# A change to a kernel

A Trainium2 kernel in raw Bass. Each change is traced through the code before it is run; then its result is given, and at the end why.

## The inputs

The reference program's inputs, by name, type and shape:

~~~text
x: float32 [4, 128, 128]
ctx_1024: float32 [4, 2048, 128]
L0_xattn_Wq: float32 [128, 128]
L0_xattn_Wk: float32 [128, 128]
L0_xattn_Wv: float32 [128, 128]
L0_xattn_Wp: float32 [128, 128]
L0_xattn_bp: float32 [128]
L0_attn_w_tor: float32 [128, 128]
L0_attn_b_tor: float32 [128]
L0_attn_in_proj_w: float32 [384, 128]
L0_attn_in_proj_b: float32 [384]
L0_attn_out_w: float32 [128, 128]
L0_attn_out_b: float32 [128]
L0_ffn_scores: float32 [512, 8]
L0_ffn_expert_weights: float32 [512, 2]
L0_ffn_expert_indices: int32 [512, 2]
L0_ffn_w1: float32 [8, 128, 512]
L0_ffn_w2: float32 [8, 512, 128]
L0_ffn_bias: float32 [128]
~~~

## The kernel

This version passes the check below. Parts that the changes do not touch are left out, as marked.

~~~python
from contextlib import ExitStack
import concourse.bass as bass
from concourse import mybir
ALU = mybir.AluOpType
ACT = mybir.ActivationFunctionType
AX = mybir.AxisListType
F32 = mybir.dt.float32
I32 = mybir.dt.int32
BF16 = mybir.dt.bfloat16
def perceiver_layer(nc, x, ctxT, w_cross, w_self, cols, in_bias, rows, exp_idx, exp_wt, w1, w2, out):
    S, B, D = x.shape
    XH, DK = 2, D // 2
    H, HD = 16, D // 16
    E, FF = w1.shape[1:]
    FC = FF // 128
# ... lines 16 to 25 stand in the diff
    FOLD_BANK = [0, 3]
    KQ_BANK = [1, 2]
    XNT_BANK = 5
    WQKV_BANK = 4
    VP_BANK = [0, 3]
    SCORE_BANK = [6, 5, 1, 2]
    PROBT_BANK = SCORE_BANK
# ... lines 33 to 58 stand in the diff
        def sem(name):
            return ctx.enter_context(nc.semaphore(name))
        bank = [ctx.enter_context(nc.psum_tensor(f"bank{i}", [128, 512], F32)) for i in range(8)]
        x_sb = sb("x_sb", [128, S, D])
        ctx_sb = sb("ctx_sb", [128, S, B])
        wc_sb = sb("wc_sb", [128, 4, D])
        ws_sb = sb("ws_sb", [128, 5, D])
        btor_sb = sb("btor_sb", [128, 1])
# ... lines 67 to 71 left out
        ident = sb("ident", [128, 128])
# ... lines 73 to 76 left out
        kq_sb = sb("kq_sb", [128, S, XH, B])
# ... lines 78 to 81 left out
        warm = sb("warm", [128, 512], mybir.dt.bfloat16)
# ... lines 83 to 92 left out
        xnT = [sb(f"xnT{i}", [128, S, B]) for i in range(3)]
        xbp = sb("xbp", [128, S, D])
        nscore = sb("nscore", [128, S, XH, B])
        nmax = sb("nmax", [128, S, XH])
        prob = sb("prob", [128, S, XH, B])
        psum_row = sb("psum_row", [128, S, XH])
        rsum = sb("rsum", [128, S, XH])
        probT = sb("probT", [128, S, XH, B])
# ... lines 101 to 115 left out
        oT = sb("oT", [128, S, B])
# ... lines 117 to 120 left out
        ident_b = sb("ident_b", [128, 128], BF16)
        picked = sb("picked", [128, S + 1, E], BF16)
# ... lines 123 to 141 stand in the diff
        acc = sb("acc", [128, 2, S, D])
        hidr = hid[:, :, :, 0:CAP]
        res = acc[:, 0]
        names = """x_in ctx_in wc_in ws_in rows_in bias_in route_in warm_done ones_done bqkv_z ident_done ident_z
        mask_z mask_done tor_z tor_done half_done stats_done mv_done ve_done rstd_done xn_done xnT_ps xnT_done
        fold_ps fold_done kq_ps kq_done vp_ps vp_done wqkv_ps wqkv_done bqkv_ps bqkv_done
        xbp_done score_ps score_done exp_done rsum_done probT_ps probT_done xo_ps x1a_done x1_done x1b_done
        qkv_ps qkv_done qk_done qk_pool sc0_done sc_done scm_done scd_done expd_done exps_done expr_done pn_done
        pv_done pv_pool pv2_done oT_ps oT_done so_ps x2_done x2b_done h_ps h_done y_ps acc_done
        picked_z picked_done tri_done onesb_done identb_done gatehi_done gater_done gatemid_done gater2_done gate3_done split_hi split_r split_mid split_lo yshi_done ysr_done ysmid_done yslo_done rank_ps most_ps code_done most_done slot_done take_done owner_z owner_done sgate_ps sgates_done sgate_done turn_ps turn_done
# ... lines 152 to 158 left out
        def _(sp):
# ... lines 160 to 162 left out
            sp.dma_start(idx_sb[:], exp_idx).then_inc(s["route_in"], 16)
            sp.dma_start(wt_sb[:], exp_wt).then_inc(s["route_in"], 16)
            sp.dma_start(btor_sb[:], cols).then_inc(s["bias_in"], 16)
            sp.wait_ge(s["bqkv_z"], 1)
            sp.dma_start(bqkv[32:33, :], in_bias).then_inc(s["bias_in"], 16)
            sp.dma_start(row_sb[:], rows.rearrange("(o r) d -> o r d", o=1).to_broadcast([128, 3, D])).then_inc(s["rows_in"], 16)
            for p in range(E // 2):
                sp.dma_start(w1_sb[:, 2 * p:2 * p + 2], w1[:, 2 * p:2 * p + 2]).then_inc(w1_in[p], 16)
                sp.dma_start(w2_sb[:, 2 * p:2 * p + 2], w2[:, 2 * p:2 * p + 2]).then_inc(w2_in[p], 16)
            sp.wait_ge(s["most_done"], 1)
# ... lines 173 to 181 stand in the diff
                    sp.dma_start(out[t], acc[:, (E - 1) % 2, t]).then_inc(s["out_done"], 16)
            sp.wait_ge(s["out_done"], 16 * S)
        @block.gpsimd
        def _(pool):
            g = nc.gpsimd
            g.memset(bqkv[:], 0.0).then_inc(s["bqkv_z"], 1)
            g.memset(ident[:], 0.0).then_inc(s["ident_z"], 1)
            pool.wait_ge(s["ident_z"], 1)
            g.affine_select(out=ident[:], in_=ident[:], compare_op=ALU.not_equal, fill=1.0, base=0,
                            pattern=[[-1, 128]], channel_multiplier=1).then_inc(s["ident_done"], 1)
            g.memset(ones[:], 1.0).then_inc(s["ones_done"], 1)
            pool.wait_ge(s["ident_done"], 1)
            g.tensor_copy(ident_b[:], ident[:]).then_inc(s["identb_done"], 1)
            g.memset(half[:], -0.5).then_inc(s["half_done"], 1)
            g.memset(ones_b[:], 1.0).then_inc(s["onesb_done"], 1)
            pool.wait_ge(s["onesb_done"], 1)
            g.affine_select(out=tri_b[:], in_=ones_b[:], compare_op=ALU.is_gt, fill=0.0, base=0,
# ... lines 199 to 206 stand in the diff
                g.tensor_tensor(rstd[0][:, 2 * i:2 * i + 2], var_eps[0][:, 2 * i:2 * i + 2], half[:, 0:2], ALU.pow).then_inc(s["rstd_done"], 1)
            pool.wait_ge(s["route_in"], 32)
            g.tensor_copy(idx_f[:], idx_sb[:]).then_inc(s["idx_done"], 1)
            g.memset(mask[:], 0.0).then_inc(s["mask_z"], 1)
# ... lines 211 to 216 stand in the diff
                            ALU.add).then_inc(s["xbp_done"], 1)
            g.memset(tor[:], 0.0).then_inc(s["tor_z"], 1)
# ... lines 219 to 225 left out
            for j in range(TOPK):
                g.tensor_tensor(pick_w[:, j], pick[:, j], wt_sb[:, :, j:j + 1].to_broadcast([128, S, E]), ALU.mult).then_inc(s["pickw_done"], 1)
            pool.wait_ge(s["pickw_done"], TOPK)
            g.tensor_tensor(gate[:], pick_w[:, 0], pick_w[:, 1], ALU.add).then_inc(s["gate_done"], 1)
            pool.wait_ge(s["gate_done"], 1)
            g.tensor_copy(gate3[:, :, 0], gate[:]).then_inc(s["gatehi_done"], 1)
            pool.wait_ge(s["gatehi_done"], 1)
            g.tensor_tensor(gate_r[:, 0], gate[:], gate3[:, :, 0], ALU.subtract).then_inc(s["gater_done"], 1)
            pool.wait_ge(s["gater_done"], 1)
            g.tensor_copy(gate3[:, :, 1], gate_r[:, 0]).then_inc(s["gatemid_done"], 1)
            pool.wait_ge(s["gatemid_done"], 1)
# ... lines 237 to 249 stand in the diff
            g.tensor_tensor(x1b[:], x1[:], row_sb[:, 1, :].rearrange("p (o d) -> p o d", o=1).to_broadcast([128, S, D]),
                            ALU.add).then_inc(s["x1b_done"], 1)
            t = S - 1
            pool.wait_ge(s["qkv_done"], S)
            g.tensor_tensor(qk[:, 0:t, t], qkv[:, 0:t, 0], qkv[:, t:t + 1, 1].to_broadcast([128, t, D]), ALU.mult).then_inc(s["qk_pool"], 1)
            t = S - 1
            pool.wait_ge(s["pn_done"], 2)
            g.tensor_tensor(pv[:, t].rearrange("p k (h d) -> p k h d", d=HD),
                            pn[:, t].rearrange("p k (h o) -> p k h o", o=1).to_broadcast([128, S, H, HD]),
# ... lines 259 to 265 left out
        def _(act):
            a = nc.scalar
            act.dma_start(wc_sb[:], w_cross).then_inc(s["wc_in"], 16)
            a.preload_act_table(ACT.Exp)
            for h in range(XH):
                act.wait_ge(s["fold_ps"], h + 1)
                for n in range(2):
                    a.activation(fold_sb[:, n, h], bank[FOLD_BANK[h]][:, n * D:(n + 1) * D], ACT.Copy).then_inc(s["fold_done"], 1)
            for h in range(XH):
                act.wait_ge(s["kq_ps"], h + 1)
                a.activation(kq_sb[:, :, h, :], bank[KQ_BANK[h]][:].rearrange("p (s k) -> p s k", s=S), ACT.Copy,
                             scale=-float(DK) ** -0.5).then_inc(s["kq_done"], 1)
# ... lines 278 to 327 stand in the diff
            with act.If_lt(fullest, LIMIT + 1):
                def gelu(e):
                    if e >= 2:
                        act.wait_ge(s["yT_ps"], e - 1)
                    for c in range(2):
# ... lines 333 to 357 stand in the diff
                    a.activation(xnT[2][:, t], bank[XNT2_BANK[t]][:, 0:B], ACT.Copy).then_inc(s["xnT_done"], 1)
                for e in range(E):
                    if e >= 2:
                        act.wait_ge(s["y_ps"], S * (e - 1))
                    for c in range(FC):
                        act.wait_ge(s["h_ps"], FC * e + c + 1)
                        a.activation(hid[:, e % 2, c], bank[H_BANK[c]][:], ACT.Gelu).then_inc(s["h_done"], 1)
        @block.vector
        def _(dve):
            v = nc.vector
            def normalise(n, t, done_stats, done_mv, ve):
                dve.wait_ge(s["stats_done"], done_stats)
# ... lines 370 to 375 stand in the diff
            for t in range(S):
                normalise(0, t, t + 1, None, None)
            dve.wait_ge(s["mv_done"], S)
            v.tensor_scalar(var_eps[0][:], mv[0][:, :, 1], EPS, None, ALU.add).then_inc(s["ve_done"], 1)
            for t in range(S):
                dve.wait_ge(s["rstd_done"], t // 2 + 1)
                v.tensor_scalar(xn[0][:, t], x_sb[:, t], mv[0][:, t, 0:1], rstd[0][:, t:t + 1], ALU.subtract,
                                ALU.mult).then_inc(s["xn_done"], 1)
            dve.wait_ge(s["xnT_ps"], S)
            v.tensor_copy(xnT[0][:].rearrange("p s b -> p (s b)"), bank[XNT_BANK][:]).then_inc(s["xnT_done"], 1)
# ... lines 386 to 393 left out
            v.tensor_tensor(picked[:, 0:S], pick[:, 0], pick[:, 1], ALU.max).then_inc(s["picked_done"], 1)
            dve.wait_ge(s["mask_done"], 1)
            for t in range(S):
                dve.wait_ge(s["score_ps"], t + 1)
                for h in range(XH):
                    v.tensor_tensor_reduce(out=nscore[:, t, h], in0=bank[SCORE_BANK[t]][:, h * B:(h + 1) * B], in1=mask[:, h],
                                           scale=1.0, scalar=3.0e38, op0=ALU.add, op1=ALU.min,
# ... lines 401 to 421 stand in the diff
            def residual_a(t):
                dve.wait_ge(s["rsum_done"], t + 1)
                dve.wait_ge(s["xo_ps"], t + 1)
                v.scalar_tensor_tensor(out=x1a[:, t], in0=bank[XO_BANK[t]][:, 0:D], scalar=rsum[:, t, 0:1], in1=xbp[:, t],
                                       op0=ALU.mult, op1=ALU.add).then_inc(s["x1a_done"], 1)
            def residual_b(t):
                dve.wait_ge(s["x1a_done"], t + 1)
                v.scalar_tensor_tensor(out=x1[:, t], in0=bank[XO_BANK[t]][:, D:2 * D], scalar=rsum[:, t, 1:2],
                                       in1=x1a[:, t], op0=ALU.mult, op1=ALU.add).then_inc(s["x1_done"], 1)
# ... lines 431 to 450 left out
            def head_sums(t):
                dve.wait_ge(s["qk_done"], 2 * t if t == S - 1 else 2 * t + 1)
                v.tensor_reduce(sc0[:, t, 0:t + 1], qk[:, t, 0:t + 1].rearrange("p k (h d) -> p k h d", d=HD), AX.X,
                                ALU.add).then_inc(s["sc0_done"], 1)
                if t:
                    if t == S - 1:
                        dve.wait_ge(s["qk_pool"], 1)
                    v.tensor_reduce(sc0[:, 0:t, t], qk[:, 0:t, t].rearrange("p q (h d) -> p q h d", d=HD), AX.X,
                                    ALU.add).then_inc(s["sc0_done"], 1)
            dve.wait_ge(s["rows_in"], 16)
            dve.wait_ge(s["xbp_done"], 1)
# ... lines 462 to 467 stand in the diff
                    residual_a(w)
                if w:
                    norm_eps(1, w - 1)
                if w < S:
                    residual_b(w)
                    norm_stats(1, x1, "x1_done", w)
# ... lines 474 to 480 stand in the diff
            head_sums(S - 1)
            def wide(ap):
                return ap.rearrange("p q (o h) -> p q o h", o=1).to_broadcast([128, 2, S, H])
            def halves(step):
                for i in range(2):
                    step(i, slice(2 * i, 2 * i + 2))
# ... lines 487 to 498 left out
            def exp_sum(i, q):
                dve.wait_ge(s["expd_done"], i + 1)
                v.tensor_reduce(exps[:, q], expd[:, q].rearrange("p q k h -> p q h k"), AX.X, ALU.add).then_inc(s["exps_done"], 1)
# ... lines 502 to 504 left out
            def probabilities(i, q):
                dve.wait_ge(s["expr_done"], i + 1)
# ... lines 507 to 513 stand in the diff
                dve.wait_ge(s["pn_done"], q // 2 + 1)
                v.tensor_tensor(pv[:, q].rearrange("p k (h d) -> p k h d", d=HD),
                                pn[:, q].rearrange("p k (h o) -> p k h o", o=1).to_broadcast([128, S, H, HD]),
                                qkv[:, :, 2].rearrange("p k (h d) -> p k h d", d=HD), ALU.mult).then_inc(s["pv_done"], 1)
# ... lines 518 to 536 left out
                v.tensor_tensor(xn3[:, t, 2], xn3_r[:, t], xn3[:, t, 1], ALU.subtract).then_inc(s["split_lo"], 1)
            for w in range(S + 3):
# ... lines 539 to 549 left out
                    norm_stats(2, x2, "x2_done", w)
                if 0 < w <= S:
# ... lines 552 to 562 stand in the diff
            with dve.If_lt(fullest, LIMIT + 1):
                for n in (0, 2):
                    lo, hi = 3 * n * CAP, min(3 * (n + 1) * CAP, SLOTS)
                    dve.wait_ge(s["xg_ps"], n + 1)
                    v.tensor_copy(xg[:, lo:hi], bank[GATHER_BANK[n]][:, 0:hi - lo]).then_inc(s["xg_done"], 1)
# ... lines 568 to 590 stand in the diff
                    v.tensor_tensor(res[:, t], bank[SUM_BANK[t]][:, 0:D], x2b[:, t], ALU.add).then_inc(s["res_done"], 1)
            with dve.Else():
                dve.wait_ge(s["gate_done"], 1)
                dve.wait_ge(s["x2b_done"], 1)
                for e in range(E):
                    for t in range(S):
# ... lines 597 to 599 left out
                        v.scalar_tensor_tensor(out=acc[:, e % 2, t], in0=bank[Y_BANK[t]][:, 0:D],
                                               scalar=gate[:, t, e:e + 1], in1=acc[:, (e - 1) % 2, t] if e else x2b[:, t],
                                               op0=ALU.mult, op1=ALU.add).then_inc(s["acc_done"], 1)
        @block.tensor
        def _(pe):
            mm, tr = nc.tensor.matmul, nc.tensor.transpose
            zero = nc.const_aps.tensor(0.0, [128, 512], F32)
# ... lines 607 to 614 stand in the diff
            for h in range(XH):
                r = slice(h * DK, (h + 1) * DK)
                for n in range(2):
                    last = mm(bank[FOLD_BANK[h]][:, n * D:(n + 1) * D], wc_sb[r, 1 + n, :], wc_sb[r, 3 * n, :], start=True, stop=True)
                last.then_inc(s["fold_ps"], 1)
            def keys(h):
                pe.wait_ge(s["fold_done"], 2 * h + 1)
                mm(bank[KQ_BANK[h]][:], fold_sb[:, 0, h], ctx_sb[:].rearrange("p s k -> p (s k)"), start=True, stop=True).then_inc(s["kq_ps"], 1)
            def values(p):
                for t in (2 * p, 2 * p + 1):
                    last = mm(bank[VP_BANK[p]][:, t % 2 * 256:t % 2 * 256 + 256], ctx_sb[:, t], fold_sb[:, 1].rearrange("p h d -> p (h d)"),
                              start=True, stop=True)
                last.then_inc(s["vp_ps"], 1)
# ... lines 628 to 630 left out
            pe.wait_ge(s["ident_done"], 1)
            for t in range(S):
                pe.wait_ge(s["xn_done"], t + 1)
                last = tr(bank[XNT_BANK][:, t * B:(t + 1) * B], xn[0][:, t], ident[:])
            last.then_inc(s["xnT_ps"], S)
# ... lines 636 to 648 stand in the diff
            for t in range(S):
                last = mm(bank[RANK_BANK][:, (t + 1) * E:(S + 1) * E], ones_b[:],
                          picked[:, t:t + 1].to_broadcast([128, S - t, E]), start=False, stop=(t == S - 1))
            last.then_inc(s["rank_ps"], 1)
            def probs_turned(t):
                pe.wait_ge(s["score_done"], XH * (t + 1))
                for h in range(XH):
                    pe.wait_ge(s["exp_done"], XH * t + h + 1)
                    last = tr(bank[PROBT_BANK[t]][:, h * B:(h + 1) * B], prob[:, t, h], ident[:])
                last.then_inc(s["probT_ps"], 1)
            def probs_out(t):
                pe.wait_ge(s["probT_done"], t + 1)
                pe.wait_ge(s["vp_done"], 2)
                for h in range(XH):
# ... lines 663 to 672 stand in the diff
                probs_turned(t)
# ... lines 674 to 679 stand in the diff
            def bias_1(t):
                if t == 0:
                    pe.wait_ge(s["ones_done"], 1)
                    pe.wait_ge(s["bqkv_done"], 1)
                elif t < S - 1:
                    pe.wait_ge(s["x1_done"], t + 2)
                else:
                    pe.wait_ge(s["xnT_done"], 1 + 1)
                mm(bank[QKV_BANK[t]][:, 0:3 * D], ones[:], bqkv[:], start=True, stop=False)
            def project(t):
# ... lines 690 to 716 stand in the diff
                    pe.wait_ge(s["pv_done"], q + 1)
# ... lines 718 to 721 left out
                for k, term in enumerate(terms):
                    last = mm(bank[OT_BANK[q]][:, 0:B], term, ident[:], start=(k == 0), stop=(k == len(terms) - 1))
                last.then_inc(s["oT_ps"], 1)
            def through_out_w(q):
                pe.wait_ge(s["oT_done"], q + 1)
                mm(bank[SO_BANK[q]][:, 0:D], oT[:, q], ws_sb[:, 4], start=True, stop=True).then_inc(s["so_ps"], 1)
            for q in range(S):
                summed(q)
# ... lines 730 to 762 stand in the diff
                        pe.wait_ge(s["xg_done"], 2 if e >= 6 else 1)
                    for c in range(FC):
                        if e and c % 2 == 0:
                            pe.wait_ge(s["hr_done"], 2 * (e - 1) + c // 2 + 1)
                        last = mm(bank[HR_BANK[c // 2]][:, c % 2 * CAP:(c % 2 + 1) * CAP], w1_sb[:, e, c * 128:(c + 1) * 128],
                                  xg[:, e * CAP:(e + 1) * CAP], start=True, stop=True)
                        if c % 2:
                            last.then_inc(s["hr_ps"], 1)
                def expert_out(e):
                    pe.wait_ge(w2_in[e // 2], 16)
                    pe.wait_ge(s["hr_done"], 2 * (e + 1))
                    if e:
                        pe.wait_ge(s["yT_done"], e)
                    for c in range(FC):
                        last = mm(bank[YT_BANK][:, 0:CAP], w2_sb[:, e, c], hidr[:, e % 2, c], start=(c == 0), stop=(c == FC - 1))
# ... lines 778 to 815 stand in the diff
                    pe.wait_ge(s["xn_done"], 2 * S + t + 1)
# ... lines 817 to 822 stand in the diff
                        if e:
                            pe.wait_ge(s["h_done"], FC * (e - 1) + c + 1)
                        mm(bank[H_BANK[c]][:], w1_sb[:, e, c * 128:(c + 1) * 128], xnT[2][:].rearrange("p s b -> p (s b)"),
                           start=True, stop=True).then_inc(s["h_ps"], 1)
                def expert_out(e):
                    pe.wait_ge(w2_in[e // 2], 16)
                    pe.wait_ge(s["h_done"], FC * (e + 1))
                    for t in range(S):
                        if e:
                            pe.wait_ge(s["acc_done"], S * (e - 1) + t + 1)
                        for c in range(FC):
                            last = mm(bank[Y_BANK[t]][:, 0:D], hid[:, e % 2, c, t * B:(t + 1) * B], w2_sb[:, e, c],
                                      start=(c == 0), stop=(c == FC - 1))
                        last.then_inc(s["y_ps"], 1)
# ... lines 837 to 842 left out
def kernel(x, ctx_1024, L0_xattn_Wq, L0_xattn_Wk, L0_xattn_Wv, L0_xattn_Wp, L0_xattn_bp, L0_attn_w_tor, L0_attn_b_tor,
# ... lines 844 to 849 left out
    A = np.asarray
    c = np.ascontiguousarray
    S, B, D = A(x).shape
    E, _, FF = A(L0_ffn_w1).shape
# ... lines 854 to 874 left out
~~~

## The check

Each version is built for the chip and then run in the instruction-level simulator with its race detector on. The run must end, and the outputs must be finite and agree with the reference within bounds. A version can fail by a data race, a semaphore race, a deadlock, NaN or inf, wrong values, a read of memory that it has not written, or a refusal by the build. The simulator fills memory that was never written with NaN and refuses most reads of bytes that still belong to an earlier tile. The race detector takes semaphore waits and drains, with what follows from them, as order. Queue order serves between TensorE's matmuls and transposes, except in the row-tile case below; on another engine it does not order a compute instruction's write after an earlier compute instruction's read, whatever the distance. It also counts as data races, when nothing orders them, two engines on one PSUM bank and 32-partition quadrant, reads included; two matmuls from different row tiles of one tiling mode into one bank and quadrant; and two Pool instructions in which different Q7 cores both read or both write the same 16 partitions, the cores being counted from each operand's start partition. A wait on an engine's compute instruction covers its earlier compute instructions. Most reads of SBUF or PSUM bytes last written under another tensor's name are refused, padding included.

## Change 1, to the kernel above

~~~diff
--- before.py
+++ after.py
@@ -16,10 +16,11 @@
     TOPK = 2
     UNPAIRED = 2
     QSCALE = float(HD) ** -0.5
-    CAP = 144
+    CHUNK = 128
+    CAP = CHUNK + CHUNK // E
     SLOTS = E * CAP
     LIMIT = CAP
-    SC = SLOTS // 128
+    SC = SLOTS // CHUNK
     CODE = 4096.0
     BIG = 1.0e13
     EPS = 1e-5
@@ -33,26 +34,25 @@
     XO_BANK = [0, 3, 6, 5]
     XNT1_BANK = [1, 2, 0, 3]
     QKV_BANK = [4, 6, 5, 1]
-    OT_BANK = [2, 0, 3, 4]
-    SO_BANK = [6, 5, 1, 2]
+    OT_BANK = [2, 3, 4, 5]
+    SO_BANK = [6, 1, 2, 3]
     RANK_BANK = 7
-    TURN_BANK = 7
+    TURN_BANK = [7, 0]
     GATE_BANK = 6
-    GATHER_BANK = [0, 3, 4]
-    HR_BANK = [5, 6]
+    GATHER_BANK = [0, 4, 5]
+    HR_BANK = [6, 1]
     YT_BANK = 7
-    YS_BANK = 1
-    SUM_BANK = [0, 3, 4, 2]
+    YS_BANK = [2] * (SC - 1) + [6]
+    SUM_BANK = [0, 4, 5, 3]
     GATE_AFTER = SO_BANK.index(GATE_BANK) + 1
     XNT2_BANK = [0, 3, 4, 6]
     WARM_BANK = 7
     H_BANK = [7, 5, 1, 2]
     Y_BANK = [0, 3, 4, 6]
-    TAKEN = [0, 4, 4, 4, 4, 4, 4]
-    TURNS = [2, 4]
-    W0, W1, W2, W3, W4, W5, W6 = 2, 0, 0, 10, 1, 1, 0
+    TURNS = 3
+    W0, W1, W2, W3, W4, W5 = [512, 512, 64], 0, 0, 2, 2, 1
     def last_expert(k):
-        return ((k + 1) * 128 - 1) // CAP
+        return min(k, E - 1)
     with ExitStack() as ctx:
         def sb(name, shape, dt=F32):
             return ctx.enter_context(nc.sbuf_tensor(name, shape, dt))
@@ -123,19 +123,19 @@
         code0 = sb("code0", [128, S, E])
         code = sb("code", [128, S, E], BF16)
         most = sb("most", [128, 1], I32)
-        slot_no = sb("slot_no", [128, CAP], BF16)
-        take = sb("take", [128, S, SLOTS], BF16)
+        slot_no = sb("slot_no", [128, CAP, E], BF16)
+        take = sb("take", [128, S, CAP, E], BF16)
         takeT = sb("takeT", [128, SC, S * B], BF16)
-        owner = sb("owner", [128, SC, E])
+        owner = sb("owner", [128, E])
         gate3 = sb("gate3", [128, S, 3, E], BF16)
         gate_r = sb("gate_r", [128, 2, S, E])
-        slot_gates = sb("slot_gates", [128, SC, 3, E])
+        shared = sb("shared", [128, 3, E])
         slot_gate = sb("slot_gate", [128, SC])
         xn3 = sb("xn3", [128, S, 3, D], BF16)
         xn3_r = sb("xn3_r", [128, S, D])
         ysr = sb("ysr", [128, 2, D])
         xg = sb("xg", [128, SLOTS])
-        yT = sb("yT", [128, SLOTS])
+        yT = sb("yT", [128, CAP, E])
         ys = sb("ys", [128, 2, D])
         ys3 = sb("ys3", [128, 2, 3, D], BF16)
         hid = sb("hid", [128, 2, FC, S * B])
@@ -173,9 +173,9 @@
             fullest = sp.alloc_register("fullest_for_sp")
             sp.reg_load(fullest, most[0:1, 0:1])
             with sp.If_lt(fullest, LIMIT + 1):
-                for t in range(S):
-                    sp.wait_ge(s["res_done"], t + 1)
-                    sp.dma_start(out[t], res[:, t]).then_inc(s["out_done"], 16)
+                for t in (0, 2):
+                    sp.wait_ge(s["res_done"], t + 2)
+                    sp.dma_start(out[t:t + 2].rearrange("s b d -> b s d"), res[:, t:t + 2]).then_inc(s["out_done"], 32)
             with sp.Else():
                 for t in range(S):
                     sp.wait_ge(s["acc_done"], S * (E - 1) + t + 1)
@@ -199,8 +199,6 @@
                             pattern=[[1, 128]], channel_multiplier=-1).then_inc(s["tri_done"], 1)
             g.iota(iota_e[:], pattern=[[1, E]], base=0, channel_multiplier=0,
                    allow_small_or_imprecise_dtypes=True).then_inc(s["iota_done"], 1)
-            g.iota(slot_no[:], pattern=[[1, CAP]], base=0, channel_multiplier=0,
-                   allow_small_or_imprecise_dtypes=True).then_inc(s["slot_done"], 1)
             pool.wait_ge(s["half_done"], 1)
             pool.wait_ge(s["ve_done"], 1)
             for i in range(2):
@@ -211,6 +209,8 @@
             pool.wait_ge(s["mask_z"], 1)
             g.affine_select(out=mask[:], in_=mask[:], compare_op=ALU.is_ge, fill=BIG, base=0,
                             pattern=[[0, XH], [-1, B]], channel_multiplier=1).then_inc(s["mask_done"], 1)
+            g.iota(slot_no[:], pattern=[[1, CAP], [0, E]], base=0, channel_multiplier=0,
+                   allow_small_or_imprecise_dtypes=True).then_inc(s["slot_done"], 1)
             pool.wait_ge(s["x_in"], 16)
             pool.wait_ge(s["rows_in"], 16)
             g.tensor_tensor(xbp[:], x_sb[:], row_sb[:, 0, :].rearrange("p (o d) -> p o d", o=1).to_broadcast([128, S, D]),
@@ -237,13 +237,6 @@
             g.tensor_tensor(gate_r[:, 1], gate_r[:, 0], gate3[:, :, 1], ALU.subtract).then_inc(s["gater2_done"], 1)
             pool.wait_ge(s["gater2_done"], 1)
             g.tensor_copy(gate3[:, :, 2], gate_r[:, 1]).then_inc(s["gate3_done"], 1)
-            g.memset(owner[:], 1.0).then_inc(s["owner_z"], 1)
-            pool.wait_ge(s["owner_z"], 1)
-            g.affine_select(out=owner[:], in_=owner[:], compare_op=ALU.is_ge, fill=0.0, base=0,
-                            pattern=[[128, SC], [-CAP, E]], channel_multiplier=1).then_inc(s["owner_z"], 1)
-            pool.wait_ge(s["owner_z"], 2)
-            g.affine_select(out=owner[:], in_=owner[:], compare_op=ALU.is_ge, fill=0.0, base=CAP - 1,
-                            pattern=[[-128, SC], [CAP, E]], channel_multiplier=-1).then_inc(s["owner_done"], 1)
             for t in range(S):
                 pool.wait_ge(s["ve_done"], 2 + t)
                 g.tensor_tensor(rstd[1][:, t:t + 1], var_eps[1][:, t:t + 1], half[:, 0:1], ALU.pow).then_inc(s["rstd_done"], 1)
@@ -278,50 +271,47 @@
             for p in range(2):
                 act.wait_ge(s["vp_ps"], p + 1)
                 a.activation(vp_sb[:, 2 * p:2 * p + 2].rearrange("p s h d -> p (s h d)"), bank[VP_BANK[p]][:], ACT.Copy).then_inc(s["vp_done"], 1)
-            for t in range(S):
-                for h in range(XH):
-                    act.wait_ge(s["score_done"], XH * t + h + 1)
-                    a.activation(prob[:, t, h], nscore[:, t, h], ACT.Exp, bias=nmax[:, t, h:h + 1], scale=-1.0,
-                                 accum_out=psum_row[:, t, h:h + 1]).then_inc(s["exp_done"], 1)
-                if t >= 1:
-                    act.wait_ge(s["probT_ps"], t)
-                    a.activation(probT[:, t - 1].rearrange("p h k -> p (h k)"),
-                                 bank[PROBT_BANK[t - 1]][:, 0:XH * B], ACT.Copy).then_inc(s["probT_done"], 1)
-            t = S - 1
-            act.wait_ge(s["probT_ps"], S)
-            a.activation(probT[:, t].rearrange("p h k -> p (h k)"), bank[PROBT_BANK[t]][:, 0:XH * B],
-                         ACT.Copy).then_inc(s["probT_done"], 1)
+            def exponential(t, h):
+                act.wait_ge(s["score_done"], XH * t + h + 1)
+                a.activation(prob[:, t, h], nscore[:, t, h], ACT.Exp, bias=nmax[:, t, h:h + 1], scale=-1.0,
+                             accum_out=psum_row[:, t, h:h + 1]).then_inc(s["exp_done"], 1)
+            def probs_by_key(t):
+                act.wait_ge(s["probT_ps"], t + 1)
+                a.activation(probT[:, t].rearrange("p h k -> p (h k)"), bank[PROBT_BANK[t]][:, 0:XH * B],
+                             ACT.Copy).then_inc(s["probT_done"], 1)
+            for t in range(S):
+                exponential(t, 0)
+                if t:
+                    probs_by_key(t - 1)
+                exponential(t, 1)
+            probs_by_key(S - 1)
             act.wait_ge(s["bqkv_ps"], 1)
             a.activation(bqkv[0:1, :], bank[WQKV_BANK][0:1, 0:3 * D], ACT.Copy).then_inc(s["bqkv_done"], 1)
             def turned(k):
                 act.wait_ge(s["turn_ps"], k + 1)
-                a.activation(takeT[:, k], bank[TURN_BANK][:], ACT.Copy).then_inc(s["turn_done"], 1)
+                a.activation(takeT[:, k], bank[TURN_BANK[k % 2]][:], ACT.Copy).then_inc(s["turn_done"], 1)
             for t in range(S):
                 act.wait_ge(s["xnT_ps"], S + t + 1)
                 a.activation(xnT[1][:, t], bank[XNT1_BANK[t]][:, 0:B], ACT.Copy).then_inc(s["xnT_done"], 1)
-                if t < TURNS[0]:
-                    turned(t)
                 act.wait_ge(s["qkv_ps"], t + 1)
                 a.activation(qkv[:, t].rearrange("p a d -> p (a d)"), bank[QKV_BANK[t]][:, 0:3 * D], ACT.Copy).then_inc(s["qkv_done"], 1)
-            for k in range(TURNS[0], TURNS[1]):
+            for k in range(TURNS):
                 turned(k)
             for i in range(2):
                 act.wait_ge(s["scd_done"], i + 1)
                 a.activation(expd[:, 2 * i:2 * i + 2].rearrange("p q k h -> p (q k h)"),
                              scd[:, 2 * i:2 * i + 2].rearrange("p q k h -> p (q k h)"), ACT.Exp).then_inc(s["expd_done"], 1)
-            a.preload_act_table(ACT.Gelu)
+            for k in range(TURNS, SC):
+                turned(k)
             for t in range(S):
                 act.wait_ge(s["oT_ps"], t + 1)
                 a.activation(oT[:, t], bank[OT_BANK[t]][:, 0:B], ACT.Copy).then_inc(s["oT_done"], 1)
-            k = TURNS[1]
-            for t in range(S):
-                while k < SC - S + t + 1:
-                    turned(k)
-                    k += 1
+            for t in range(S):
                 act.wait_ge(s["xn_done"], 2 * S + t + 1)
                 a.activation(xn3[:, t, 0], xn[2][:, t], ACT.Copy).then_inc(s["split_hi"], 1)
                 act.wait_ge(s["split_r"], t + 1)
                 a.activation(xn3[:, t, 1], xn3_r[:, t], ACT.Copy).then_inc(s["split_mid"], 1)
+            a.preload_act_table(ACT.Gelu)
             act.wait_ge(s["most_done"], 1)
             fullest = act.alloc_register("fullest_for_act")
             act.reg_load(fullest, most[0:1, 0:1])
@@ -333,25 +323,26 @@
                         act.wait_ge(s["hr_ps"], 2 * e + c + 1)
                         a.activation(hidr[:, e % 2, 2 * c:2 * c + 2], bank[HR_BANK[c]][:, 0:2 * CAP].rearrange("p (c n) -> p c n", c=2),
                                      ACT.Gelu).then_inc(s["hr_done"], 1)
-                def parts(k):
+                def part_hi(k):
                     if k >= 2:
                         act.wait_ge(s["scatter_done"], k - 1)
                     act.wait_ge(s["ys_done"], k + 1)
                     a.activation(ys3[:, k % 2, 0], ys[:, k % 2], ACT.Copy).then_inc(s["yshi_done"], 1)
+                def part_mid(k):
                     act.wait_ge(s["ysr_done"], k + 1)
                     a.activation(ys3[:, k % 2, 1], ysr[:, k % 2], ACT.Copy).then_inc(s["ysmid_done"], 1)
                 act.wait_ge(s["xg_ps"], 2)
                 a.activation(xg[:, 3 * CAP:6 * CAP], bank[GATHER_BANK[1]][:, 0:3 * CAP], ACT.Copy).then_inc(s["xg_act"], 1)
-                k = 0
-                for e in range(E + 1):
-                    if e < E:
-                        gelu(e)
-                    while k < SC and last_expert(k) < e - 1:
-                        parts(k)
-                        k += 1
-                while k < SC:
-                    parts(k)
-                    k += 1
+                for e in range(E):
+                    gelu(e)
+                    if e >= 2:
+                        part_hi(e - 2)
+                        part_mid(e - 2)
+                part_hi(SC - 3)
+                part_mid(SC - 3)
+                for step in (part_hi, part_mid):
+                    step(SC - 2)
+                    step(SC - 1)
             with act.Else():
                 for t in range(S):
                     act.wait_ge(s["xnT_ps"], 2 * S + t + 1)
@@ -370,6 +361,8 @@
                 v.bn_aggr(mv[n][:, t], stats[n][:, t]).then_inc(s["mv_done"], 1)
             v.memset(warm[:], 0.0).then_inc(s["warm_done"], 1)
             v.memset(picked[:], 0.0).then_inc(s["picked_z"], 1)
+            dve.wait_ge(s["ident_done"], 1)
+            v.tensor_reduce(owner[:], ident[:].rearrange("p (n e) -> p e n", e=E), AX.X, ALU.add).then_inc(s["owner_done"], 1)
             dve.wait_ge(s["x_in"], 16)
             for t in range(S):
                 v.bn_stats(stats[0][:, t], x_sb[:, t]).then_inc(s["stats_done"], 1)
@@ -401,21 +394,19 @@
                                            accum_out=nmax[:, t, h:h + 1]).then_inc(s["score_done"], 1)
             dve.wait_ge(s["wqkv_ps"], 1)
             v.tensor_copy(wqkv_sb[:].rearrange("p a d -> p (a d)"), bank[WQKV_BANK][:, 0:3 * D]).then_inc(s["wqkv_done"], 1)
-            dve.wait_ge(s["rank_ps"], 1)
-            v.scalar_tensor_tensor(out=code0[:], in0=picked[:, 0:S], scalar=-CODE,
-                                   in1=bank[RANK_BANK][:, 0:S * E].rearrange("p (t e) -> p t e", e=E),
-                                   op0=ALU.mult, op1=ALU.add).then_inc(s["code_done"], 1)
-            v.tensor_reduce(most[:], bank[RANK_BANK][:, S * E:(S + 1) * E], AX.X, ALU.max).then_inc(s["most_done"], 1)
-            dve.wait_ge(s["code_done"], 1)
-            v.tensor_scalar(code[:], code0[:], CODE, None, ALU.add).then_inc(s["code_done"], 1)
-            dve.wait_ge(s["slot_done"], 1)
-            dve.wait_ge(s["code_done"], 2)
-            def slots_taken(step):
-                for t in range(TAKEN[step], TAKEN[step + 1]):
-                    v.tensor_tensor(take[:, t].rearrange("p (e n) -> p e n", e=E), slot_no[:].rearrange("p (o n) -> p o n", o=1).to_broadcast([128, E, CAP]),
-                                    code[:, t].rearrange("p (e o) -> p e o", o=1).to_broadcast([128, E, CAP]),
-                                    ALU.is_equal).then_inc(s["take_done"], E)
-            slots_taken(0)
+            def ranks():
+                dve.wait_ge(s["rank_ps"], 1)
+                v.scalar_tensor_tensor(out=code0[:], in0=picked[:, 0:S], scalar=-CODE,
+                                       in1=bank[RANK_BANK][:, 0:S * E].rearrange("p (t e) -> p t e", e=E),
+                                       op0=ALU.mult, op1=ALU.add).then_inc(s["code_done"], 1)
+                v.tensor_reduce(most[:], bank[RANK_BANK][:, S * E:(S + 1) * E], AX.X, ALU.max).then_inc(s["most_done"], 1)
+                dve.wait_ge(s["code_done"], 1)
+                v.tensor_scalar(code[:], code0[:], CODE, None, ALU.add).then_inc(s["code_done"], 1)
+            def slots_taken(t):
+                dve.wait_ge(s["slot_done"], 1)
+                dve.wait_ge(s["code_done"], 2)
+                v.tensor_tensor(take[:, t], slot_no[:], code[:, t:t + 1].to_broadcast([128, CAP, E]),
+                                ALU.is_equal).then_inc(s["take_done"], 1)
             def row_sums(t):
                 dve.wait_ge(s["exp_done"], XH * (t + 1))
                 v.reciprocal(rsum[:, t], psum_row[:, t]).then_inc(s["rsum_done"], 1)
@@ -462,6 +453,8 @@
             for w in range(S + 1):
                 if w < S:
                     row_sums(w)
+                if w == 0:
+                    ranks()
                 if w:
                     norm_mv(1, w - 1)
                 if w < S:
@@ -474,7 +467,7 @@
                 if w:
                     norm_apply(1, x1, w - 1)
             for t in range(S):
-                slots_taken(1 + t)
+                slots_taken(t)
                 products(t)
                 if t:
                     head_sums(t - 1)
@@ -507,7 +500,6 @@
                 v.tensor_tensor(pn[:, q], expd[:, q], wide(expr[:, q]), ALU.mult).then_inc(s["pn_done"], 1)
             for step in (add_toroidal, row_max, less_max):
                 halves(step)
-            slots_taken(1 + S)
             for step in (exp_sum, inverse, probabilities):
                 halves(step)
             def weigh_values(q):
@@ -552,11 +544,13 @@
                     norm_apply(2, x2, w - 1)
             dve.wait_ge(s["owner_done"], 1)
             dve.wait_ge(s["sgate_ps"], 1)
-            v.tensor_tensor(slot_gates[:], bank[GATE_BANK][:, 0:SC * 3 * E].rearrange("p (k g e) -> p k g e", g=3, e=E),
-                            owner[:].rearrange("p k (o e) -> p k o e", o=1).to_broadcast([128, SC, 3, E]), ALU.mult)\
+            v.tensor_tensor(shared[:], bank[GATE_BANK][:, 3 * E:6 * E].rearrange("p (g e) -> p g e", g=3),
+                            owner[:].rearrange("p (o e) -> p o e", o=1).to_broadcast([128, 3, E]), ALU.mult)\
                 .then_inc(s["sgates_done"], 1)
-            dve.wait_ge(s["sgates_done"], 1)
-            v.tensor_reduce(slot_gate[:], slot_gates[:].rearrange("p k g e -> p k (g e)"), AX.X, ALU.add).then_inc(s["sgate_done"], 1)
+            v.tensor_reduce(slot_gate[:, 0:E], bank[GATE_BANK][:, 0:3 * E].rearrange("p (k g) -> p k g", g=3), AX.X, ALU.add)\
+                .then_inc(s["sgates_done"], 1)
+            dve.wait_ge(s["sgates_done"], 2)
+            v.tensor_reduce(slot_gate[:, E:SC], shared[:], AX.XY, ALU.add).then_inc(s["sgate_done"], 1)
             dve.wait_ge(s["most_done"], 1)
             fullest = dve.alloc_register("fullest_for_dve")
             dve.reg_load(fullest, most[0:1, 0:1])
@@ -568,23 +562,24 @@
                 dve.wait_ge(s["sgate_done"], 1)
                 def by_feature(e):
                     dve.wait_ge(s["yT_ps"], e + 1)
-                    v.tensor_copy(yT[:, e * CAP:(e + 1) * CAP], bank[YT_BANK][:, 0:CAP]).then_inc(s["yT_done"], 1)
+                    v.tensor_copy(yT[:, :, e], bank[YT_BANK][:, 0:CAP]).then_inc(s["yT_done"], 1)
                 def gated(k):
                     dve.wait_ge(s["ys_ps"], k + 1)
-                    v.tensor_scalar(ys[:, k % 2], bank[YS_BANK][:, 0:D], slot_gate[:, k:k + 1], None, ALU.mult).then_inc(s["ys_done"], 1)
+                    v.tensor_scalar(ys[:, k % 2], bank[YS_BANK[k]][:, 0:D], slot_gate[:, k:k + 1], None, ALU.mult).then_inc(s["ys_done"], 1)
+                def gated_rest(k):
                     dve.wait_ge(s["yshi_done"], k + 1)
                     v.tensor_tensor(ysr[:, k % 2], ys[:, k % 2], ys3[:, k % 2, 0], ALU.subtract).then_inc(s["ysr_done"], 1)
+                def gated_low(k):
                     dve.wait_ge(s["ysmid_done"], k + 1)
                     v.tensor_tensor(ys3[:, k % 2, 2], ysr[:, k % 2], ys3[:, k % 2, 1], ALU.subtract).then_inc(s["yslo_done"], 1)
-                k = 0
                 for e in range(E):
                     by_feature(e)
-                    while k < SC and last_expert(k) < e:
-                        gated(k)
-                        k += 1
-                while k < SC:
-                    gated(k)
-                    k += 1
+                    if e:
+                        for step in (gated, gated_rest, gated_low):
+                            step(e - 1)
+                for step in (gated, gated_rest, gated_low):
+                    step(SC - 2)
+                    step(SC - 1)
                 dve.wait_ge(s["x2b_done"], 1)
                 for t in range(S):
                     dve.wait_ge(s["sum_ps"], t + 1)
@@ -607,8 +602,8 @@
             def keep_warm(n, cols=512):
                 for _ in range(n):
                     mm(bank[WARM_BANK][:, 0:cols], warm[:, 0:128], warm[:, 0:cols], start=True, stop=True)
-            for _ in range(W0):
-                mm(bank[WARM_BANK][:], zero[:, 0:128], zero, start=True, stop=True)
+            for n in W0:
+                mm(bank[WARM_BANK][:, 0:n], zero[:, 0:128], zero[:, 0:n], start=True, stop=True)
             pe.wait_ge(s["warm_done"], 1)
             keep_warm(W1)
             pe.wait_ge(s["wc_in"], 16)
@@ -636,13 +631,13 @@
             pe.wait_ge(s["fold_done"], 2 * XH)
             values(0)
             values(1)
+            pe.wait_ge(s["kq_done"], 2)
+            pe.wait_ge(s["xnT_done"], 1)
+            for t in range(S):
+                mm(bank[SCORE_BANK[t]][:, 0:XH * B], xnT[0][:, t], kq_sb[:, t].rearrange("p h k -> p (h k)"),
+                   start=True, stop=True).then_inc(s["score_ps"], 1)
             pe.wait_ge(s["ws_in"], 16)
             mm(bank[WQKV_BANK][:, 0:3 * D], ws_sb[:, 0], ws_sb[:, 1:4].rearrange("p a d -> p (a d)"), start=True, stop=True).then_inc(s["wqkv_ps"], 1)
-            pe.wait_ge(s["kq_done"], 2)
-            pe.wait_ge(s["xnT_done"], 1)
-            for t in range(S):
-                mm(bank[SCORE_BANK[t]][:, 0:XH * B], xnT[0][:, t], kq_sb[:, t].rearrange("p h k -> p (h k)"),
-                   start=True, stop=True).then_inc(s["score_ps"], 1)
             pe.wait_ge(s["picked_done"], 1)
             pe.wait_ge(s["tri_done"], 1)
             mm(bank[RANK_BANK][:, 0:(S + 1) * E], tri_b[:], picked[:].rearrange("p t e -> p (t e)"), start=True, stop=False)
@@ -663,10 +658,6 @@
                     last = mm(bank[XO_BANK[t]][:, h * D:(h + 1) * D], probT[:, t, h], vp_sb[:, t, h], start=True, stop=True)
                 last.then_inc(s["xo_ps"], 1)
             probs_turned(0)
-            pe.wait_ge(s["bias_in"], 32)
-            pe.wait_ge(s["wqkv_done"], 1)
-            mm(bank[WQKV_BANK][0:1, 0:3 * D], btor_sb[:], ws_sb[:, 1:4].rearrange("p a d -> p (a d)"), start=True, stop=True)\
-                .then_inc(s["bqkv_ps"], 1)
             pe.wait_ge(s["most_done"], 1)
             for t in range(1, S):
                 keep_warm(W2)
@@ -674,6 +665,10 @@
                 probs_out(t - 1)
             keep_warm(W2)
             probs_out(S - 1)
+            pe.wait_ge(s["bias_in"], 32)
+            pe.wait_ge(s["wqkv_done"], 1)
+            mm(bank[WQKV_BANK][0:1, 0:3 * D], btor_sb[:], ws_sb[:, 1:4].rearrange("p a d -> p (a d)"), start=True, stop=True)\
+                .then_inc(s["bqkv_ps"], 1)
             def transpose_1(t):
                 pe.wait_ge(s["xn_done"], S + t + 1)
                 tr(bank[XNT1_BANK[t]][:, 0:B], xn[1][:, t], ident[:]).then_inc(s["xnT_ps"], 1)
@@ -690,27 +685,25 @@
                 pe.wait_ge(s["xnT_done"], 1 + t + 1)
                 mm(bank[QKV_BANK[t]][:, 0:3 * D], xnT[1][:, t], wqkv_sb[:].rearrange("p a d -> p (a d)"), start=False, stop=True)\
                     .then_inc(s["qkv_ps"], 1)
+            def chunk(t, k):
+                return take[:, t, 0:CHUNK, k] if k < E else take[:, t, CHUNK:CAP].rearrange("p n e -> p (n e)")
             def turn(k):
-                pe.wait_ge(s["take_done"], S * (last_expert(k) + 1))
-                if k:
-                    pe.wait_ge(s["turn_done"], k)
+                if k > 1:
+                    pe.wait_ge(s["turn_done"], k - 1)
                 for t in range(S):
-                    last = mm(bank[TURN_BANK][:, t * B:(t + 1) * B], take[:, t, k * 128:(k + 1) * 128], ident_b[:], start=True, stop=True)
+                    if k == 0:
+                        pe.wait_ge(s["take_done"], t + 1)
+                    last = mm(bank[TURN_BANK[k % 2]][:, t * B:(t + 1) * B], chunk(t, k), ident_b[:], start=True, stop=True)
                 last.then_inc(s["turn_ps"], 1)
+            for t in range(S):
+                transpose_1(t)
+                bias_1(t)
+                project(t)
             pe.wait_ge(s["identb_done"], 1)
-            bias_1(0)
-            transpose_1(0)
-            for t in range(1, S):
-                if t <= TURNS[0]:
-                    turn(t - 1)
-                project(t - 1)
-                bias_1(t)
-                transpose_1(t)
-            project(S - 1)
-            for k in range(TURNS[0], TURNS[1]):
+            pe.wait_ge(s["xnT_done"], 1 + S)
+            for k in range(SC):
                 turn(k)
-            pe.wait_ge(s["turn_done"], TURNS[1])
-            keep_warm(W3)
+                keep_warm(W3, 256)
             pe.wait_ge(s["qkv_done"], S)
             def summed(q):
                 if q < UNPAIRED:
@@ -730,33 +723,38 @@
                 if q:
                     through_out_w(q - 1)
             through_out_w(S - 1)
-            for k in range(TURNS[1], SC):
-                turn(k)
+            def gather(t):
+                for part in range(3):
+                    pe.wait_ge(s[("split_hi", "split_mid", "split_lo")[part]], t + 1)
+                    for n in range(3):
+                        lo, hi = 3 * n, min(3 * (n + 1), E)
+                        last = mm(bank[GATHER_BANK[n]][:, 0:(hi - lo) * CAP], xn3[:, t, part],
+                                  take[:, t, :, lo:hi].rearrange("p n e -> p e n"),
+                                  start=(t == 0 and part == 0), stop=(t == S - 1 and part == 2))
+                        if t == S - 1 and part == 2:
+                            last.then_inc(s["xg_ps"], 1)
+            pe.wait_ge(s["turn_done"], SC)
+            for t in range(S - 1):
+                gather(t)
+                keep_warm(W4)
             pe.wait_ge(s["x2_done"], GATE_AFTER)
             pe.wait_ge(s["gate3_done"], 1)
             for k in range(SC):
                 for t in range(S):
-                    last = mm(bank[GATE_BANK][:, k * 3 * E:(k + 1) * 3 * E], take[:, t, k * 128:(k + 1) * 128],
-                              gate3[:, t].rearrange("p g e -> p (g e)"), start=(t == 0), stop=(t == S - 1))
+                    cols, gates = ((slice(3 * k, 3 * k + 3), gate3[:, t, :, k]) if k < E else
+                                   (slice(3 * E, 6 * E), gate3[:, t].rearrange("p g e -> p (g e)")))
+                    last = mm(bank[GATE_BANK][:, cols], chunk(t, k), gates, start=(t == 0), stop=(t == S - 1))
             last.then_inc(s["sgate_ps"], 1)
+            gather(S - 1)
             pe.wait_ge(s["most_done"], 1)
             fullest = pe.alloc_register("fullest_for_pe")
             pe.reg_load(fullest, most[0:1, 0:1])
             with pe.If_lt(fullest, LIMIT + 1):
-                for t in range(S):
-                    for part in range(3):
-                        pe.wait_ge(s[("split_hi", "split_mid", "split_lo")[part]], t + 1)
-                        for n in range(3):
-                            lo, hi = 3 * n * CAP, min(3 * (n + 1) * CAP, SLOTS)
-                            last = mm(bank[GATHER_BANK[n]][:, 0:hi - lo], xn3[:, t, part], take[:, t, lo:hi],
-                                      start=(t == 0 and part == 0), stop=(t == S - 1 and part == 2))
-                            if t == S - 1 and part == 2:
-                                last.then_inc(s["xg_ps"], 1)
                 def hidden(e):
                     pe.wait_ge(w1_in[e // 2], 16)
                     if e == 0:
                         pe.wait_ge(s["x2_done"], S)
-                        pe.wait_ge(s["sgates_done"], 1)
+                        pe.wait_ge(s["sgates_done"], 2)
                     if 3 <= e < 6:
                         pe.wait_ge(s["xg_act"], 1)
                     else:
@@ -778,38 +776,42 @@
                     last.then_inc(s["yT_ps"], 1)
                 def by_slot(k):
                     pe.wait_ge(s["yT_done"], last_expert(k) + 1)
-                    if k:
+                    if 0 < k < SC - 1:
                         pe.wait_ge(s["ys_done"], k)
-                    tr(bank[YS_BANK][:, 0:D], yT[:, k * 128:(k + 1) * 128], ident[:]).then_inc(s["ys_ps"], 1)
-                def scatter(k):
-                    if k == 0:
+                    y = yT[:, 0:CHUNK, k] if k < E else yT[:, CHUNK:CAP].rearrange("p n e -> p (n e)")
+                    tr(bank[YS_BANK[k]][:, 0:D], y, ident[:]).then_inc(s["ys_ps"], 1)
+                def scatter(k, part):
+                    if k == 0 and part == 0:
                         pe.wait_ge(s["xg_done"], 2)
                         pe.wait_ge(s["xg_act"], 1)
-                    for part in range(3):
-                        pe.wait_ge(s[("yshi_done", "ysmid_done", "yslo_done")[part]], k + 1)
-                        for t in range(S):
-                            last = mm(bank[SUM_BANK[t]][:, 0:D], takeT[:, k, t * B:(t + 1) * B], ys3[:, k % 2, part],
-                                      start=(k == 0 and part == 0), stop=(k == SC - 1 and part == 2))
-                            if k == SC - 1 and part == 2:
-                                last.then_inc(s["sum_ps"], 1)
-                    if k < SC - 1:
+                    pe.wait_ge(s[("yshi_done", "ysmid_done", "yslo_done")[part]], k + 1)
+                    for t in range(S):
+                        last = mm(bank[SUM_BANK[t]][:, 0:D], takeT[:, k, t * B:(t + 1) * B], ys3[:, k % 2, part],
+                                  start=(k == 0 and part == 0), stop=(k == SC - 1 and part == 2))
+                        if k == SC - 1 and part == 2:
+                            last.then_inc(s["sum_ps"], 1)
+                    if k < SC - 1 and part == 2:
                         last.then_inc(s["scatter_done"], 1)
-                k = 0
-                for e in range(E + 1):
-                    if e < E:
-                        hidden(e)
+                for e in range(E):
+                    hidden(e)
                     if e:
                         expert_out(e - 1)
-                    while k < SC and last_expert(k) < e - 1:
-                        by_slot(k)
-                        if k:
-                            scatter(k - 1)
-                        k += 1
-                while k < SC:
-                    by_slot(k)
-                    scatter(k - 1)
-                    k += 1
-                scatter(SC - 1)
+                    if e >= 2:
+                        by_slot(e - 2)
+                    if e >= 3:
+                        for part in range(3):
+                            scatter(e - 3, part)
+                expert_out(E - 1)
+                by_slot(SC - 3)
+                for part in range(3):
+                    scatter(SC - 4, part)
+                by_slot(SC - 2)
+                by_slot(SC - 1)
+                for part in range(3):
+                    scatter(SC - 3, part)
+                for part in range(3):
+                    scatter(SC - 2, part)
+                    scatter(SC - 1, part)
             with pe.Else():
                 for t in range(S):
                     keep_warm(W5)
@@ -817,6 +819,7 @@
                     tr(bank[XNT2_BANK[t]][:, 0:B], xn[2][:, t], ident[:]).then_inc(s["xnT_ps"], 1)
                 pe.wait_ge(s["xnT_done"], 1 + 2 * S)
                 pe.wait_ge(s["x2_done"], S)
+                pe.wait_ge(s["sgates_done"], 2)
                 def hidden(e):
                     pe.wait_ge(w1_in[e // 2], 16)
                     for c in range(FC):
~~~

### Trace

1. The diff in order, with no judgement.
- Constants: CAP = 128 + 128 // E. With E = 8, CAP = 144, SLOTS = 1152, SC = 9. The bank tables OT, SO, TURN ([7, 0]), GATHER, HR, YS and SUM change. W0 becomes a list; W1..W5 = 0, 0, 2, 2, 1. TURNS = 3.
- SBUF: `slot_no` [128, CAP, E], `take` [128, S, CAP, E], `owner` [128, E], `shared`, `yT` [128, CAP, E].
- SP: two output DMAs, each incrementing `out_done` by 32.
- Pool: the `slot_no` iota moves, the owner block goes.
- ACT: exponentials and probT copies interleave; `turned` alternates banks; Gelu preload moves; the parts split.
- DVE: owner by reduction, `ranks`, `slots_taken(t)`, gate sums, split `gated`.
- PE: scores before wqkv, bias product later, transpose/bias/project order, `turn` with `keep_warm(W3, 256)` after each, `gather` before the branch, new by_slot/scatter order.

2. Output DMA. `sp.wait_ge(s["res_done"], t + 2)` gives 2 and 4, covering res 0,1 and 2,3. Two increments of 32 give 64 = 16 * S. The Trainium skill, in "DMA: Bandwidth & Descriptors", allows a completion increment that is a larger multiple of 16, the issuer adding the excess. The source is [128, 2, D] with partitions in dim 0, and the destination view has the same shape. The counts agree.

3. Owner and slot layout. `ident[:].rearrange("p (n e) -> p e n", e=E)` summed over n gives 1 where p mod 8 = e. The ninth chunk is `take[:, t, CHUNK:CAP]` flattened as (n e): 16 * 8 = 128 columns, with expert p mod 8. These agree. Gate columns are 3 per k up to 24, then 24:48; `shared` reads 24:48. DVE waits `ident_done` before reading ident. The `sgates_done` wait of 2 covers the two writers. `slot_no` is written by iota under its own name and `slot_done` is awaited in `slots_taken`.

4. Early PE order. Score writes go to banks 6, 5, 1, 2 after `kq_done` 2 and `xnT_done` 1, which free banks 1, 2 and 5. ACT runs exp(0,0), exp(0,1), exp(1,0), probs_by_key(0), exp(1,1). Does probs_by_key(0) block exp(1,1) in a circle? It needs `probT_ps` 1 from `probs_turned(0)`, which needs only exp_done 2. No circle. PE then waits `most_done` 1; DVE produces it in `ranks()` after `row_sums(0)`, which needs exp_done 2, and rank_ps precedes on PE. That closes too.

5. Projection loop. t = 0: transpose into bank 1, bias into 4 after `bqkv_done`. t = 1: transpose into 2, bias into 6 after `x1_done` 3 (XO_BANK[2] = 6 read). t = 2: transpose into 0, bias into 5 after `x1_done` 4. t = 3: transpose into 3, bias into 1 after `xnT_done` 2. ACT copies xnT then qkv in the same order. Each bank is free when written.

6. Turns. PE runs
`for k in range(SC): turn(k); keep_warm(W3, 256)`.
`turn(k)` waits `turn_done` k - 1 only for k > 1 and writes `bank[TURN_BANK[k % 2]]`: k = 0 bank 7, k = 1 bank 0, k = 2 bank 7 after turn_done 1, k = 8 bank 7 after turn_done 7. For the turns alone this is right: the reader of the same bank two turns back has finished.

7. Where does the warm-up write? `mm(bank[WARM_BANK][:, 0:cols], warm[:, 0:128], warm[:, 0:cols], start=True, stop=True)`, with `WARM_BANK = 7` unchanged and W3 = 2. So after turn(0) fills bank 7, columns 0:512, and raises `turn_ps` to 1, PE at once issues two matmuls into bank 7, columns 0:256, all four quadrants. The reader is ACT: `act.wait_ge(s["turn_ps"], k + 1)`, then `a.activation(takeT[:, k], bank[TURN_BANK[k % 2]][:], ACT.Copy)`, reading columns 0:512 of bank 7 for k = 0.

8. Does any wait order that read against the warm matmuls? Between `last.then_inc(s["turn_ps"], 1)` of turn(0) and keep_warm there is none. The deleted lines were `pe.wait_ge(s["turn_done"], TURNS[1])` before `keep_warm(W3)`; that wait went with them. turn(1) has no turn_done wait either, so its keep_warm is equally unordered with turned(0). At k = 2, turn(2) waits turn_done 1, and keep_warm again overwrites bank 7 before turned(2). At k = 8 the later `pe.wait_ge(s["turn_done"], SC)` follows keep_warm, so it comes too late. TensorE queue order serves between PE's own matmuls and transposes, the row-tile case apart, and does not order ACT's read. The PSUM page of the Trainium skill says a TensorE write and a ScalarE read in one bank and quadrant at once is a collision, and a write over unread columns would also lose token columns 0:256 to zeros from `warm`. This is a data race on every even k.

9. Remaining banks. Gather uses 0, 4, 5 after `turn_done` 9 and after through_out_w(3) waited `oT_done` 4; keep_warm(W4) into 7 there follows turn_done 9 and is clean. The gate uses bank 6 after `x2_done` 1. HR uses 6 and 1 after `x2_done` 4 and sgates_done 2. YS_BANK[8] = 6 comes after hr_done 16 was awaited in expert_out(7). SUM 0, 4, 5 wait xg_done 2 and xg_act 1; bank 3 waits x2_done 4.

10. Deadlock and legality. ACT turns 0..2 then waits `scd_done`; PE stalls at turn(4) on turn_done 3 or turn(5) on 4. DVE needs only qkv_done and take's own inputs for scd, so it proceeds. At the tail ACT part_hi(8) needs scatter_done 7, from scatter(6), whose parts are already done, and by_slot(8) precedes it. Gather's moving operand is 3 * 144 = 432 columns, within 512. SBUF grows by 2016 B for slot_no and shrinks by 256 + 768 B for owner and slot gates, so growth is small.

11. Weighing. No cycle and no illegal operand appears in the printed lines. The fault met is the write of keep_warm into bank 7 between a turn and its copy, unordered on every schedule. Wrong values would follow as well, but the race detector should meet the unordered accesses first. The forecast is a data race.

Verdict before the run: it fails with a data race (chance of passing: 3 in 100).

### Result

The version failed with a data race.

~~~text
PsumBankConflict: PSUM bank conflict (core 0): Activation READ(bank7) and the earlier PE WRITE(bank7) both use PSUM bank 7, partitions 0-31, and nothing orders them: the earlier instruction is PE instruction #68 and engine Activation is only synchronized with PE instructions through #60.
Prior Instruction I-1008 :  PE Matmult out=[dt.float32@bank7_set:[[512, 128], [1, 256]]] in=[dt.bfloat16@warm_set:[[512, 128], [1, 256]], dt.bfloat16@warm_set:[[512, 128], [1, 128]]] start_tensor_calc=True stop_tensor_calc=True tile_size=(128, 128) tile_position=(0, 0) 
Current Instruction I-231 : ACT Activation wait:S[turn_ps]>=1 out=[dt.bfloat16@takeT_set:[[4608, 128], [1, 512]]] in=[dt.float32@bank7_set:[[512, 128], [1, 512]], 0, 1, 0] func=ActivationFunctionType.Copy  update:S[turn_done]++1
~~~

## Trying a fix

Steps 7 and 8 found this. PE instruction #68 is a 256-column `keep_warm(W3, 256)` matmul into bank7; the ACT read waiting on `turn_ps` >= 1 is `turned(0)`. Activation is synchronized only through PE #60. The warm-up needs a bank outside `TURN_BANK`; `XNT1_BANK[1]` is already drained.

~~~diff
--- before.py
+++ after.py
@@ -600,7 +600,7 @@
             mm, tr = nc.tensor.matmul, nc.tensor.transpose
             zero = nc.const_aps.tensor(0.0, [128, 512], F32)
-            def keep_warm(n, cols=512):
+            def keep_warm(n, cols=512, b=WARM_BANK):
                 for _ in range(n):
-                    mm(bank[WARM_BANK][:, 0:cols], warm[:, 0:128], warm[:, 0:cols], start=True, stop=True)
+                    mm(bank[b][:, 0:cols], warm[:, 0:128], warm[:, 0:cols], start=True, stop=True)
             for n in W0:
                 mm(bank[WARM_BANK][:, 0:n], zero[:, 0:128], zero[:, 0:n], start=True, stop=True)
@@ -704,5 +704,5 @@
             for k in range(SC):
                 turn(k)
-                keep_warm(W3, 256)
+                keep_warm(W3, 256, XNT1_BANK[1])
             pe.wait_ge(s["qkv_done"], S)
             def summed(q):
~~~

Bank 2 is last read by ACT's `xnT` copy for t = 1, covered by `xnT_done` 1 + S before the turns. Its next use is `OT_BANK[0]`, written by PE with a start flag. No semaphore count or space changes. The `keep_warm(W4)` calls stay in bank 7 after `turn_done` SC. The remaining risk is a second fault in the large reordering or in left-out lines; the printed waits appear closed, so passing is likely. Chance of passing: 80 in 100.

The patched version passed the check.

The run confirms that moving only these warm-up matmuls to bank 2 removes the race, and the check met no second fault behind it; the patched version was not run on a chip. It cures the fault: bank 7 keeps the turned data until ACT's copy. No wait is added, and the two fillers after each turn stay. A wait for `turn_done` of k + 1 before `keep_warm` would also order the fillers after the copies; it was not run.

## Why change 1 failed

The deciding rule is in the check and in the PSUM page of the Trainium skill: accesses of two engines to one bank and quadrant need an order. Before the change, `pe.wait_ge(s["turn_done"], TURNS[1])` stood before `keep_warm(W3)`. The code shows harm on a chip too: the matmuls can zero half of the bank before the copy, and an overlap raises `PSUM_COLLISION`. Not run on a chip.

The trace in hindsight. The forecast before the first run was right, and steps 7 and 8 decided it. The message shows the race on the copy for k = 0. By count in the code, its prior instruction is the second warm matmul after turn(1), which step 8 also called unordered with turned(0). It does not show the later even k.

Step 10 is loose: "PE stalls at turn(4) on turn_done 3 or turn(5) on 4". ACT completes turned(0) to turned(2) before its `scd_done` wait, so `turn_done` reaches 3 and turn(4) gets through; turn(5), which needs 4, waits for the later copies. The step also says that DVE needs only `qkv_done` and take's own inputs for scd. `head_sums(S - 1)` waits for Pool's product through `qk_pool` too, and Pool issues that product after its own wait for `qkv_done`. The finding of no cycle stands.

The patched version leaves the output DMAs, owner reduction, gather and tail order as they were, so the simulator raised nothing against steps 2, 3, 9 and 10.

To carry over. When filler matmuls are moved or a wait before them is deleted, list the bank they write and check that every other engine's read or write of that bank in the same quadrants is ordered before or after them, and that no data still to be read is overwritten, even when the filler's result is never used.
